# A change to a kernel

A Trainium2 kernel in raw Bass. Each change is traced through the code before it is run; then its result is given, and at the end why.

## The inputs

From the reference program:

~~~python
kernel_name = 'mk_perceiver_d1_seqx_r4_670a15'
~~~

The reference program's inputs, by name, type and shape:

~~~text
x: float32 [4, 256, 256]
ctx_1024: float32 [4, 4096, 256]
L0_xattn_w1_w: float32 [256, 256]
L0_xattn_w1_b: float32 [256]
L0_xattn_w2_w: float32 [256, 512]
L0_xattn_w2_b: float32 [256]
L0_attn_q_w: float32 [256, 256]
L0_attn_q_b: float32 [256]
L0_attn_k_w: float32 [256, 256]
L0_attn_k_b: float32 [256]
L0_attn_v_w: float32 [256, 256]
L0_attn_v_b: float32 [256]
L0_attn_o_w: float32 [256, 256]
L0_attn_o_b: float32 [256]
L0_ffn_gate_w: float32 [8, 256]
L0_ffn_wg: float32 [8, 1024, 256]
L0_ffn_wu: float32 [8, 1024, 256]
L0_ffn_wd: float32 [8, 256, 1024]
~~~

## The kernel

This version passes the check below. Parts that the changes do not touch are left out, as marked.

~~~python
import concourse.bass as bass
from concourse import mybir
from contextlib import ExitStack
F32 = mybir.dt.float32
F32R = mybir.dt.float32r
I32 = mybir.dt.int32
BF16 = mybir.dt.bfloat16
ALU = mybir.AluOpType
ACT = mybir.ActivationFunctionType
X_AXIS = mybir.AxisListType.X
P = 128
BATCH, NTOK, D = 4, 256, 256
# ... lines 13 to 17 left out
DC = D // P
KT = KEYS // P
BANK = 512
# ... lines 21 to 25 left out
HEADS, DH, WIN = 16, 16, 64
HPC = P // DH
KEY0 = [0, P - WIN]
STRIPS = 3
UNITS = [(t, hc) for t in range(2) for hc in range(DC)]
QUAD = 32
QUADS = P // QUAD
SIDES = 2
GROUPS = SIDES
WORK = [(b, u) for b in range(BATCH) for u in range(len(UNITS))]
LOOK = 3
GROUP0 = [GROUPS * n for n in range(len(WORK) + 1)]
E, INNER, TOPK = 8, 1024, 2
# ... lines 39 to 50 left out
KEPT = STRIPS * HEADS * QUAD
# ... lines 52 to 56 left out
ROWS_HEADS = [len(UNITS), 2 * len(UNITS), 3 * len(UNITS), len(WORK) - 2, len(WORK)]
# ... lines 58 to 61 left out
SETUP_AT, SETUP_BANK = CHUNKS - 3, [6, 7, 3, 3]
LATE_STATS, LATE_ROOT, LATE_NORM, LATE_TURN, LATE_COPY = 4, 10, [9, 11], 12, 14
FIRST_AT, SECOND_AT = [1, 2, 3, 5], [4, 6, 7, 8]
# ... lines 65 to 70 stand in the diff
PARTS = 3
FILL_AT = {0: (2, 0), 1: (2, 1), 2: (1, 2), 3: (1, 3), 5: (3, 0), 6: (3, 1), 7: (2, 2), 8: (2, 3), 9: (3, 2), 10: (3, 3)}
FILL_ORDER = [(0, 0), (0, 1), (0, 2), (0, 3), (1, 0), (1, 1)] + list(FILL_AT.values())
# ... lines 74 to 79 left out
def perceiver(nc, x, ctx, ctx_cols, first_weights, w2_b, second_weights, third_weights, o_b, up_weights, down_weights, out):
    stack = ExitStack()
    with stack:
        def sb(name, cols, dt=F32):
            return stack.enter_context(nc.sbuf_tensor(name, [P, cols], dt))
        def sem(name):
            return stack.enter_context(nc.semaphore(name))
# ... lines 87 to 90 left out
        region_w = sb("region_w", RAW * DC * BANK)
# ... lines 92 to 100 left out
        raw = [region_w[:, n * DC * BANK:(n + 1) * DC * BANK].rearrange("p (c n) -> p c n", c=DC) for n in range(RAW)]
        xn01 = [scores[s][:, (CHUNKS - 1) * BANK:].rearrange("p (t d) -> p t d", t=TPB) for s in range(2)]
        qT_f, k_side_f, v_wide_f, sl0, sl1, sl2, sl3 = cut(region_a, [DC * TOK, SIDES * DC * TOK, BATCH * KEPT] + [HPC * P] * 4)
        qT = qT_f.rearrange("p (c n) -> p c n", c=DC)
        k_side = k_side_f.rearrange("p (a c n) -> p a c n", a=SIDES, c=DC)
        local = [s.rearrange("p (h k) -> p h k", h=HPC) for s in (sl0, sl1, sl2, sl3)]
        _, pT_f, _, headsT_f = cut(region_s, [TILES * D, 4 * BANK, DC * TOK, DC * TOK])
        pT = pT_f.rearrange("p (r k n) -> p r k n", r=4, k=TPG)
        v_wide = v_wide_f.rearrange("p (t h n) -> p t h n", t=BATCH * STRIPS, h=HEADS)
        headsT = headsT_f.rearrange("p (c n) -> p c n", c=DC)
# ... lines 111 to 115 left out
        x3n = x3n_f.rearrange("p (t d) -> p t d", t=TILES)
        place_row = place_row_f.bitcast(BF16).rearrange("p (i r) -> p i r", i=PICKS)
# ... lines 118 to 123 stand in the diff
        xr_t = sb("residual", TILES * D)
        xr = xr_t[:, :].rearrange("p (t d) -> p t d", t=TILES)
# ... lines 126 to 131 left out
        wide_parts = two_parts("wide", (SPLIT + 1) * DC * BANK)
        turned_parts = two_parts("turned", 2 * BANK)
        ctxT_hi, ctxT_lo = [t[:, 0:SPLIT * DC * BANK].rearrange("p (r c n) -> p r c n", r=SPLIT, c=DC) for t in wide_parts]
        val_hi, val_lo = [t[:, 0:SPLIT * DC * BANK].rearrange("p (r k d) -> p r k d", r=VALS, k=PAIR) for t in wide_parts]
        late_rows = sb("late_rows", TPB * D)[:, :].rearrange("p (t d) -> p t d", t=TPB)
        xn = [*xn01, late_rows, late_rows]
        bf_hi, bf_lo = [t[:, SPLIT * DC * BANK:].rearrange("p (n c k) -> p n c k", n=2, c=DC) for t in wide_parts]
        pT_hi, pT_lo = [t[:, :].rearrange("p (r k n) -> p r k n", r=2, k=PAIR) for t in turned_parts]
        w_hi, w_lo = [t[:, 0:RING * DC * BANK].rearrange("p (r c n) -> p r c n", r=RING, c=DC) for t in wide_parts]
# ... lines 141 to 143 left out
        qwT, kwT, vwT, owT, gwT, qbc, kbc, vbc = cut(third_sb, [DC * D] * 4 + [DC * E] + [DC] * 3)
        qwT, kwT, vwT, owT, gwT = [part.rearrange("p (c n) -> p c n", c=DC) for part in (qwT, kwT, vwT, owT, gwT)]
        gate = sb("centred_gate", DC * E)[:, :].rearrange("p (c e) -> p c e", c=DC)
        even_share, gate_mean = sb("even_share", P), sb("gate_mean", E)
        ident = sb("ident", P)
# ... lines 149 to 158 left out
        head_rows = sb("head_rows", HPC)
# ... lines 160 to 162 left out
        obr = sb("ob_rows", D)
# ... lines 164 to 172 left out
        linv = sb("inv_sums", TPB)
        oT_t = sb("cross_outT", DC * NTOK)[:, :]
# ... lines 175 to 182 stand in the diff
        level = sb("level_with_top", TILES * E)[:, :].rearrange("p (t e) -> p t e", t=TILES)
        nth = sb("choices", TOPK * BLOCKS * E, BF16)[:, :].rearrange("p (n t e) -> p n t e", n=TOPK, t=BLOCKS)
# ... lines 185 to 206 left out
        psum = stack.enter_context(nc.psum_tensor("psum", [P, 8 * BANK], F32))
        bank = [psum[:, n * BANK:(n + 1) * BANK] for n in range(8)]
        mean_sum = bank[6][:, BANK - E:BANK]
# ... lines 210 to 212 left out
        first_loaded, b2_loaded, second_loaded, third_loaded = sem("first_loaded"), sem("b2_loaded"), sem("second_loaded"), sem("third_loaded")
        ob_loaded = sem("ob_loaded")
# ... lines 215 to 221 left out
        queries_high, queries_ready = sem("queries_high"), sem("queries_ready")
# ... lines 223 to 231 left out
        shifting, bias2_ready = sem("shifting"), sem("bias2_ready")
        rstd_ready, x2_turned, x2T_ready, biased = sem("rstd_ready"), sem("x2_turned"), sem("x2T_ready"), sem("biased")
# ... lines 234 to 240 stand in the diff
        p3_done, p3_act = sem("p3_done"), sem("p3_act")
        gate_centred, behind_scaled = sem("gate_centred"), sem("behind_scaled")
# ... lines 243 to 271 left out
        def seen_scores():
            return psum[:, 0:QUADS * BANK].rearrange("p (j n) -> p j n", j=QUADS)[:, :, 0:SIDES * P].rearrange(
                "p j (a k) -> p j a k", a=SIDES)
        def values_of(b, a, strips):
            return v_wide[:, b * STRIPS:(b + 1) * STRIPS][:, strips, a::SIDES, a * DH:(a + 1) * DH]
# ... lines 277 to 300 left out
        def over_keys(cols):
            return cols.rearrange("p (h a) -> p h a", a=1).broadcast_to([P, HPC, P])
# ... lines 303 to 305 left out
        def _(sp):
# ... lines 307 to 326 left out
            sp.dma_start(b2r[:, :], w2_b.rearrange("(a n) -> a n", a=1).broadcast_to([P, D])).then_inc(b2_loaded, 16)
# ... lines 328 to 335 left out
            sp.dma_start(third_sb, third_weights).then_inc(third_loaded, 16)
            sp.dma_start(obr[:, :], o_b.rearrange("(a n) -> a n", a=1).broadcast_to([P, D])).then_inc(ob_loaded, 16)
# ... lines 338 to 374 left out
            sp.wait_ge(local_done, len(WORK))
            load_up(0)
            sp.wait_ge(localpv_done, 2 * len(UNITS))
            load_up(1)
            sp.wait_ge(localpv_done, 3 * len(UNITS))
# ... lines 380 to 382 left out
            sp.wait_ge(localpv_done, len(WORK))
# ... lines 384 to 401 left out
        def _(pool):
# ... lines 403 to 406 left out
            nc.gpsimd.memset(ident[:, :], 0.0).then_inc(pool_step, 1)
# ... lines 408 to 450 left out
            nc.gpsimd.affine_select(out=head_rows[:, :], in_=head_rows[:, :], compare_op=ALU.is_ge, fill=0.0, base=0,
                                    pattern=[[-DH, HPC]], channel_multiplier=1).then_inc(pool_step, 1)
            pool.wait_ge(pool_step, 8)
            for t in range(TPB):
                nc.gpsimd.affine_select(out=mask[t][:, :], in_=mask[t][:, :], compare_op=ALU.is_ge, fill=MASKED, base=WIN - t * P + KEY0[t],
                                        pattern=[[1, P]], channel_multiplier=-1).then_inc(consts, 1)
            nc.gpsimd.affine_select(out=head_rows[:, :], in_=head_rows[:, :], compare_op=ALU.is_ge, fill=0.0, base=DH - 1,
                                    pattern=[[DH, HPC]], channel_multiplier=-1).then_inc(consts, 1)
            pool.wait_ge(consts, N_CONST)
            pool.wait_ge(first_consts, 3)
            nc.gpsimd.tensor_copy(mask[1][WIN:P, :], mask[0][WIN:P, :]).then_inc(pool_step, 1)
            pool.wait_ge(pool_step, 9)
            nc.gpsimd.tensor_copy(ident_b[:, :], ident[:, :]).then_inc(masks_ready, 1)
            for t in range(TPB):
                nc.gpsimd.tensor_copy(mask_b[t][:, :].rearrange("p (a k) -> p a k", a=SIDES),
                                      mask[t][:, :].rearrange("p (a k) -> p a k", a=1).broadcast_to([P, SIDES, P])).then_inc(masks_ready, 1)
            def root(rows, at, done):
                two = slice(2 * rows, 2 * rows + 2)
                pool.wait_ge(var_ready, at)
                nc.gpsimd.tensor_tensor(sd[:, two], mv[:, two, 1], eps_c[:, :].broadcast_to([P, 2]), ALU.add).then_inc(sd_ready, 1)
                pool.wait_ge(sd_ready, at)
                nc.gpsimd.tensor_tensor(rstd[:, two], sd[:, two], minus_half[:, :].broadcast_to([P, 2]), ALU.pow).then_inc(rstd_ready, 1)
                pool.wait_ge(rstd_ready, done)
            def root_second(b):
                two = slice(2 * b, 2 * b + 2)
                root(b, SECOND_AT[b], ROOT_SECOND[b])
                nc.gpsimd.tensor_tensor(shift[:, two], mv[:, two, 0], rstd[:, two], ALU.mult).then_inc(shifting, 1)
                pool.wait_ge(shifting, b + 1)
                nc.gpsimd.tensor_tensor(shift[:, two], zeros[:, 0:2], shift[:, two], ALU.subtract).then_inc(bias2_ready, 1)
# ... lines 480 to 486 stand in the diff
            def add_b2(b):
                part = xr[:, b * TPB:(b + 1) * TPB, :]
                pool.wait_ge(b2_loaded, 16)
                pool.wait_ge(xn_ready, FIRST_AT[b] * TPB)
                nc.gpsimd.tensor_tensor(part, part, b2r[:, :].rearrange("p (a d) -> p a d", a=1).broadcast_to([P, TPB, D]),
                                        ALU.add).then_inc(b2_added, 1)
# ... lines 493 to 520 left out
                        root(b + 2, FIRST_AT[b + 2], ROOT_FIRST[b + 2])
                    if b < 2 and g == PAIRS - 1:
                        add_b2(b + 2)
# ... lines 524 to 531 stand in the diff
                    pool.wait_ge(heads_ready, GATE_MEAN + 1)
                    nc.gpsimd.tensor_tensor(gate, gwT, gate_mean[:, :].rearrange("p (a e) -> p a e", a=1).broadcast_to([P, DC, E]),
                                            ALU.subtract).then_inc(gate_centred, 1)
                if n == LAST_BIAS:
                    rows_biased(BATCH - 1)
            pool.indirect_dma_start(out=xg[AHEAD - 1], out_offset=None, in_=up_weights.rearrange("e m p (a n) -> (e m p a) n", n=D),
                                    in_offset=bass.IndirectOffsetOnAxis(ap=spare_i[:, 0:1], axis=0)).then_inc(spare_gathered, 16)
            for s in range(2):
                pool.wait_ge(rstd3_ready, s + 1)
                for t in range(*LAST_ROWS[s]):
                    nc.gpsimd.tensor_scalar(x3n[:, t, :], xr[:, t, :], mv[:, t, 0:1], rstd[:, t:t + 1],
                                            ALU.subtract, ALU.mult).then_inc(x3_ready[s], 1)
            def gather_rows(j):
# ... lines 545 to 547 left out
                pool.indirect_dma_start(
                    out=xg[n], out_offset=None,
                    in_=x3_dram, in_offset=bass.IndirectOffsetOnAxis(ap=token[:, j:j + 1], axis=0)).then_inc(xg_loaded[n], 16)
            def store_results(j):
# ... lines 552 to 558 left out
                nc.gpsimd.tensor_tensor(pool_pause[:, 0:1], zeros[:, 0:1], zeros[:, 0:1], ALU.add).then_inc(paused, 1)
                pool.indirect_dma_start(
                    out=sum_dram, out_offset=bass.IndirectOffsetOnAxis(ap=token[:, j:j + 1], axis=0),
                    in_=yt[n], in_offset=None, compute_op=ALU.add).then_inc(y_stored[n], 16)
            pool.wait_ge(rstd3_ready, len(LAST_ROWS))
            pool.wait_ge(behind_ready, 1)
            nc.gpsimd.tensor_tensor(behind[:, :], behind[:, :], rstd[:, :], ALU.mult).then_inc(behind_scaled, 1)
# ... lines 566 to 578 left out
            for n in range(SLOT_TILES - ADDED):
                pool.indirect_dma_start(
                    out=back[n], out_offset=None,
                    in_=sum_dram, in_offset=bass.IndirectOffsetOnAxis(ap=token[:, ADDED + n:ADDED + n + 1], axis=0)).then_inc(rows_back[n], 16)
# ... lines 583 to 593 left out
        def _(act):
            def deviation(s):
                two = slice(2 * s, 2 * s + 2)
                act.wait_ge(var_ready, FIRST_AT[s])
                nc.scalar.activation(sd[:, two], mv[:, two, 1], ACT.Sqrt, bias=eps_c[:, :]).then_inc(sd_ready, 1)
            def copy(dst, src):
                return nc.scalar.activation(dst, src, ACT.Copy)
            def setup_copy(b):
                act.wait_ge(setup_turned, b + 1)
                copy(xnT[:, :, b * NTOK:(b + 1) * NTOK], bank[SETUP_BANK[b]].rearrange("p (c n) -> p c n", c=DC)).then_inc(setup_out, 1)
            def queries_high_part(b):
                act.wait_ge(queries_done, b + 1)
                for kc in range(DC):
                    nc.scalar.activation(bf_hi[:, b % 2, kc], bank[2 + kc][:, 0:NTOK], ACT.Identity,
                                         bias=b1c[:, kc:kc + 1]).then_inc(queries_high, 1)
# ... lines 609 to 614 left out
            def rows_normed(b):
                act.wait_ge(bias2_ready, b + 1)
                for t in range(TPB):
                    at = b * TPB + t
                    nc.scalar.activation(x2n[:, t, :], xr[:, at, :], ACT.Identity, bias=shift[:, at:at + 1], scale=rstd[:, at:at + 1]).then_inc(xn_ready, 1)
            def rows_turned(b):
                act.wait_ge(x2_turned, b + 1)
                copy(x2nT[:, :, b * NTOK:(b + 1) * NTOK], bank[7].rearrange("p (c n) -> p c n", c=DC)).then_inc(x2T_ready, 1)
            for i in range(BATCH // 2):
                for n in range(2):
                    b = i * 2 + n
                    def ctx_out(ch):
# ... lines 627 to 632 left out
                        copy(ctxT_hi[:, at % SPLIT], raw[at % RAW]).then_inc(ctxT_high, 1)
# ... lines 634 to 644 left out
                    def values_high(g):
                        value_room(act, b, g)
                        act.wait_ge(ctx_loaded[n][g // 4], (b // 2) * 16 + 16)
                        copy(val_hi[:, value_slot(b, g)], ctx_sb[n][:, g * PAIR:(g + 1) * PAIR, :]).then_inc(val_high_act, 1)
# ... lines 649 to 666 left out
                    for g in range(PAIRS):
                        act.wait_ge(probs_turned, b * PAIRS + g + 1 + FIRST)
                        act.wait_ge(pv_done, b * PAIRS + max(g - 1, 0) + FIRST)
                        copy(pT_hi[:, g % 2], probs_bank(g).rearrange("p (k n) -> p k n", k=PAIR)).then_inc(probsT_high, 1)
# ... lines 671 to 683 left out
            def project_out(b, f):
                act.wait_ge(proj_done, FILL_ORDER.index((b, f)) + 1)
                cols = slice(b * NTOK, (b + 1) * NTOK)
                for c in range(DC):
                    part = bank[7][:, c * NTOK:(c + 1) * NTOK]
                    if f == 0:
                        last = nc.scalar.activation(qT[:, c, cols], part, ACT.Identity, bias=qbc[:, c:c + 1])
                    elif f == 1:
                        for a in range(SIDES):
                            last = nc.scalar.activation(k_side[:, a, c, cols], part, ACT.Identity, bias=kb_side[a][:, c:c + 1],
                                                        scale=side[:, a:a + 1])
                    else:
                        act.wait_ge(zeroed, 2)
                        strips, width = ((slice(0, STRIPS, 2), BANK), (slice(1, 2), D))[f - 2]
                        last = copy(values_of(b, c, strips), values_from(bank[7][:, 0:width], c))
                last.then_inc(proj_out, 1)
            def local_softmax(n):
                b, u = WORK[n]
                act.wait_ge(less_max, n + 1)
                nc.scalar.activation(local[u], local[u], ACT.Exp, scale=float(DH) ** -0.5).then_inc(local_exp, 1)
            def local_evict(n):
                b, u = WORK[n]
                for g in range(GROUPS):
# ... lines 707 to 721 stand in the diff
                nc.scalar.activation(sd[:, part], mv[:, part, 1], ACT.Sqrt, bias=eps_c[:, :]).then_inc(sd3_ready, 1)
            def rows_turned3(s):
                t0, t1 = LAST_ROWS[s]
                act.wait_ge(p3_done, s + 1)
                copy(xrT[:, :, t0 * P:t1 * P], bank[ROWS_BANK[s]][:, 0:DC * (t1 - t0) * P].rearrange("p (c n) -> p c n", c=DC)).then_inc(p3_act, 1)
            def high(k):
# ... lines 728 to 730 left out
                copy(w_hi[:, k % RING], group_of(k)).then_inc(high_ready, 1)
            local_softmax(0)
            project_out(1, 0)
            local_softmax(1)
            project_out(1, 1)
# ... lines 736 to 746 stand in the diff
                    rows_turned3(0)
                if n + LOOK < len(WORK):
                    local_softmax(n + LOOK)
                if n + LOOK == len(WORK) - 1:
                    nc.scalar.activation(act_pause[:, 2:3], zeros[:, 0:1], ACT.Sqrt)
                if n == LAST_TURN:
                    rows_turned(BATCH - 1)
                if n in FILL_AT:
# ... lines 755 to 761 stand in the diff
            rows_turned3(2)
            act.wait_ge(bias3_ready, 1)
            nc.scalar.activation(x3n[:, 4, :], xr[:, 4, :], ACT.Identity, bias=shift[:, 4:5], scale=rstd[:, 4:5]).then_inc(x3_ready[2], 1)
# ... lines 765 to 767 left out
            nc.scalar.activation(x3n[:, 5, :], xr[:, 5, :], ACT.Identity, bias=shift[:, 5:6], scale=rstd[:, 5:6]).then_inc(x3_ready[2], 1)
            high(1)
            nc.scalar.activation(act_pause[:, 3:4], zeros[:, 0:1], ACT.Exp)
            def tile_step(j):
# ... lines 772 to 775 left out
                nc.scalar.activation(silu[n][:, 0:BANK], bank[0], ACT.Silu).then_inc(silu_ready, 1)
                act.wait_ge(g_done, j * 2 + 2)
                nc.scalar.activation(silu[n][:, BANK:INNER], bank[1], ACT.Silu).then_inc(silu_ready, 1)
# ... lines 779 to 786 left out
            def tile_hidT(j, n):
                for half in range(2):
                    act.wait_ge(hid_turned, j * 2 + half + 1)
                    copy(hidT[n][:, half * BANK:(half + 1) * BANK], bank[4 + half]).then_inc(hidT_ready, 1)
# ... lines 791 to 798 left out
        def _(dve):
# ... lines 800 to 811 left out
            def normalise(s, rows=None):
# ... lines 813 to 818 left out
                for t in rows or range(2 * s, 2 * s + 2):
                    nc.vector.tensor_scalar(xn[s][:, t - 2 * s, :], xr[:, t, :], mv[:, t, 0:1], rstd[:, t:t + 1],
                                            ALU.subtract, ALU.mult).then_inc(xn_ready, 1)
# ... lines 822 to 824 left out
            def key_sides():
                dve.wait_ge(third_loaded, 16)
                then(nc.vector.tensor_reduce(side[:, :], head_rows[:, :].rearrange("p (j a) -> p a j", a=SIDES), axis=X_AXIS, op=ALU.add))
                for a in range(SIDES):
                    for c in range(DC):
                        nc.vector.tensor_tensor(kb_side[a][:, c:c + 1], kbc[:, c:c + 1], side[:, a:a + 1], ALU.mult).then_inc(sides_ready, 1)
                dve.wait_ge(sides_ready, SIDES * DC)
            def first_queries():
                dve.wait_ge(proj_done, 1)
                for c in range(DC):
                    last = nc.vector.tensor_scalar(qT[:, c, 0:NTOK], bank[2][:, c * NTOK:(c + 1) * NTOK], qbc[:, c:c + 1], None, ALU.add)
                last.then_inc(proj_out, 1)
            def first_keys():
                dve.wait_ge(proj_done, 2)
                for a in range(SIDES):
                    for c in range(DC):
                        last = nc.vector.tensor_scalar(k_side[:, a, c, 0:NTOK], bank[3][:, c * NTOK:(c + 1) * NTOK], kbc[:, c:c + 1], side[:, a:a + 1],
                                                       ALU.add, ALU.mult)
# ... lines 843 to 850 left out
            def local_max(n):
                b, u = WORK[n]
                dve.wait_ge(local_done, n + 1)
# ... lines 854 to 868 stand in the diff
                    def ctx_low(b, ch):
                        at = b * CHUNKS + ch
# ... lines 871 to 881 left out
                    def outputs(b):
                        dve.wait_ge(fused_done, b + 1)
                        dve.wait_ge(b2_added, b + 1)
                        for t in range(TPB):
                            part = xr[:, b * TPB + t, :]
                            last = nc.vector.scalar_tensor_tensor(out=part, in0=bank[6 + t][:, 0:D], scalar=linv[:, t:t + 1], in1=part,
                                                                  op0=ALU.mult, op1=ALU.add)
                        last.then_inc(rest_added, 1)
                        dve.wait_ge(rest_added, b + 1)
                        for t in range(TPB):
                            part = xr[:, b * TPB + t, :]
                            last = nc.vector.tensor_tensor(part, part, bank[6 + t][:, D:2 * D], ALU.add)
# ... lines 894 to 897 left out
                    def queries_low(b):
                        for kc in range(DC):
                            dve.wait_ge(queries_high, b * DC + kc + 1)
                            last = nc.vector.scalar_tensor_tensor(out=bf_lo[:, b % 2, kc], in0=bank[2 + kc][:, 0:NTOK],
                                                                  scalar=b1c[:, kc:kc + 1], in1=bf_hi[:, b % 2, kc].bitcast(F32),
                                                                  op0=ALU.add, op1=ALU.subtract)
                        last.then_inc(queries_ready, 1)
# ... lines 905 to 909 left out
                    for ch in range(CHUNKS):
# ... lines 911 to 913 left out
                        if b == 0 and ch < ACT_EVICTS:
                            dve.wait_ge(scores_out, (ch + 1) * TPB + FIRST)
                            both = region_s[:, :].rearrange("p (t k) -> p t k", t=TPB)[:, :, ch * BANK:(ch + 1) * BANK]
                            then(nc.vector.tensor_reduce(cmax[:, :, ch], both, axis=X_AXIS, op=ALU.max))
                        for t in range(TPB if b > 0 or ch >= ACT_EVICTS else 0):
                            dve.wait_ge(scores_done, b * (CHUNKS * TPB) + (ch * TPB + t + 1) + FIRST)
                            nc.vector.tensor_scalar(scores[t][:, ch * BANK:(ch + 1) * BANK], score_bank(ch, t), float(D) ** -0.5, LOWEST, ALU.mult, ALU.max,
                                                    accum_out=cmax[:, t, ch:ch + 1]).then_inc(scores_out, 1)
                            if ch == CHUNKS - 1:
                                dve.wait_ge(scores_out, b * (CHUNKS * TPB) + ch * TPB + t + 1 + FIRST)
                                nc.vector.tensor_reduce(nmax[:, t:t + 1], cmax[:, t, :], axis=X_AXIS, op=ALU.max, negate=True).then_inc(max_ready, 1)
# ... lines 925 to 936 left out
                    for g in range(PAIRS):
# ... lines 938 to 943 left out
                            dve.wait_ge(x_loaded[b + 2], 16)
                            statistics(range((b + 2) * TPB, (b + 3) * TPB))
# ... lines 946 to 951 stand in the diff
                            first_queries()
                        if b == BATCH - 1 and g == 2:
# ... lines 954 to 961 left out
                    then(nc.vector.tensor_reduce(lsum[:, :], lpart, axis=X_AXIS, op=ALU.add))
                    then(nc.vector.reciprocal(linv[:, :], lsum[:, :]))
                    dve.wait_ge(pv_done, b * PAIRS + PAIRS + FIRST)
                    for c in range(DC):
                        last = nc.vector.tensor_copy(oT[:, c, :], bank[6 + c][:, 0:NTOK])
# ... lines 967 to 970 left out
            def output(s):
# ... lines 972 to 975 left out
                nc.vector.tensor_tensor(part, part, bank[ROWS_BANK[s]][:, 0:(t1 - t0) * D].rearrange("p (t d) -> p t d", t=t1 - t0),
                                        ALU.add).then_inc(heads_added, 1)
                dve.wait_ge(heads_added, s + 1)
                statistics(range(t0, t1))
            def inverse_root(s):
                part = slice(*LAST_ROWS[s])
                dve.wait_ge(sd3_ready, s + 1)
                nc.vector.reciprocal(rstd[:, part], sd[:, part]).then_inc(rstd3_ready, 1)
            def normalise_rows(s):
                inverse_root(s)
                dve.wait_ge(rstd3_ready, s + 1)
                for t in range(*LAST_ROWS[s]):
                    nc.vector.tensor_scalar(x3n[:, t, :], xr[:, t, :], mv[:, t, 0:1], rstd[:, t:t + 1],
                                            ALU.subtract, ALU.mult).then_inc(x3_ready[s], 1)
# ... lines 990 to 992 left out
            for n in range(len(WORK)):
                if n + 1 < len(WORK):
# ... lines 995 to 1000 stand in the diff
                dve.wait_ge(high_ready, k + 1)
# ... lines 1002 to 1009 stand in the diff
            inverse_root(2)
            dve.wait_ge(rstd3_ready, 3)
            part = slice(*LAST_ROWS[2])
            nc.vector.scalar_tensor_tensor(out=shift[:, part], in0=mv[:, part, 0], scalar=-1.0, in1=rstd[:, part],
                                           op0=ALU.mult, op1=ALU.mult).then_inc(bias3_ready, 1)
# ... lines 1015 to 1019 left out
            def over_e(col):
                return col[:, :].rearrange("p (t a) -> p t a", a=1).broadcast_to([P, TILES, E])
            ranked = priority[:, :].rearrange("p (a e) -> p a e", a=1).broadcast_to([P, TILES, E])
            for n in range(TOPK):
                left = (seen, less_top)[n]
                then(nc.vector.tensor_reduce(top[n][:, :], left, axis=X_AXIS, op=ALU.max))
                then(nc.vector.tensor_tensor(level, left, over_e(top[n]), ALU.is_equal))
                then(nc.vector.tensor_tensor(level, level, ranked, ALU.mult))
                then(nc.vector.tensor_reduce(winner[n][:, :], level, axis=X_AXIS, op=ALU.max))
                nc.vector.tensor_tensor(nth[:, n, 0:TILES, :], ranked, over_e(winner[n]), ALU.is_equal).then_inc(picks_ready, 1)
                dve.wait_ge(picks_ready, n + 1)
                if n == 0:
                    then(nc.vector.scalar_tensor_tensor(out=less_top, in0=nth[:, 0, 0:TILES, :], scalar=LOWEST, in1=seen, op0=ALU.mult, op1=ALU.add))
# ... lines 1033 to 1036 left out
            def over_t(cols):
                return cols.rearrange("p (a e) -> p a e", a=1).broadcast_to([P, TILES, E])
            then(nc.vector.tensor_tensor(started, counts.rearrange("p (e a) -> p e a", a=1).broadcast_to([P, E, E]),
                                         steps[:, :].rearrange("p (a k) -> p a k", a=1).broadcast_to([P, E, E]), ALU.is_gt))
            nc.vector.tensor_tensor(level, ranks, over_t(first_slot[:, :]), ALU.add)
            then(nc.vector.tensor_reduce(need[:, 0:E], started, axis=X_AXIS, op=ALU.add))
            then(nc.vector.tensor_tensor(weighed, need[:, :].rearrange("p (a f) -> p a f", a=1).broadcast_to([P, E, E + 1]), lower_i, ALU.mult))
            then(nc.vector.tensor_reduce(more_at[:, :], weighed, axis=X_AXIS, op=ALU.add))
            then(nc.vector.scalar_tensor_tensor(out=past_first, in0=ranks, scalar=float(P), in1=over_t(more_at[:, :]), op0=ALU.is_ge, op1=ALU.mult))
            then(nc.vector.tensor_tensor(level, level, past_first, ALU.add))
# ... lines 1047 to 1064 left out
            nc.vector.tensor_tensor(pairs(place_tile[:, :, 2], PICKS), is_tile, per_pick(tile_of_token, EVEN), ALU.mult).then_inc(tiles_placed, 1)
# ... lines 1066 to 1076 left out
            nc.vector.tensor_tensor(token[:, :], beside[:, :], found[:, 1], ALU.add).then_inc(tokens_ready, 1)
# ... lines 1078 to 1096 left out
            def tile_y(j, n):
# ... lines 1098 to 1102 left out
                if j < SLOT_TILES - 1:
                    nc.vector.tensor_scalar(yt[n], bank[6][:, 0:D], weight[:, j:j + 1], None, ALU.mult).then_inc(y_ready, 1)
                else:
                    dve.wait_ge(shared_added, 1)
                    nc.vector.scalar_tensor_tensor(out=yt[n], in0=bank[0][:, 0:D], scalar=weight[:, j:j + 1], in1=back[1],
                                                   op0=ALU.mult, op1=ALU.add).then_inc(y_ready, 1)
            tile_xgT(0, 0)
            dve.wait_ge(weights_found, 1)
            nc.vector.tensor_reduce(weight[:, :], bank[6][:, 0:PARTS * EVEN].rearrange("p (v j) -> p j v", v=PARTS)[:, 0:SLOT_TILES],
                                    axis=X_AXIS, op=ALU.add).then_inc(tokens_ready, 1)
            for j in range(SLOT_TILES):
# ... lines 1114 to 1127 left out
                if j == 2:
                    nc.vector.tensor_copy(before_last[:, :], token[:, ADDED:ADDED + 1])
                    nc.vector.tensor_copy(last_tokens, token[:, ADDED + 1:ADDED + 2].broadcast_to([P, P])).then_inc(tokens_wide, 1)
# ... lines 1131 to 1135 left out
                if j == 1:
                    then(nc.vector.tensor_tensor(begun, more_start, more_at[:, 1:E].rearrange("p (a e) -> p a e", a=1).broadcast_to([P, MORE, E - 1]),
                                                 ALU.is_ge))
                    with nc.allow_low_precision(reason="a count up to 7"):
                        nc.vector.tensor_reduce(owner[:, :], begun, axis=X_AXIS, op=ALU.add).then_inc(owner_ready, 1)
            dve.wait_ge(y_ready, ADDED + 1)
            dve.wait_ge(rows_back[0], 16)
            nc.vector.tensor_tensor(back[0], yt[ADDED % 2], back[0], ALU.add).then_inc(rows_added, 1)
            dve.wait_ge(rows_back[1], 16)
            dve.wait_ge(shared_done, 1)
            nc.vector.tensor_tensor(back[1], back[1], bank[7][:, 0:D], ALU.add).then_inc(shared_added, 1)
            tile_y(SLOT_TILES - 1, 0)
        @block.tensor
        def _(pe):
# ... lines 1150 to 1195 left out
            def local_score(n):
                b, u = WORK[n]
                t, hc = UNITS[u]
# ... lines 1199 to 1215 left out
            for i in range(BATCH // 2):
                for n in range(2):
                    b = i * 2 + n
                    def score(ch):
                        if ch == 0:
                            pe.wait_ge(queries_ready, b + 1)
# ... lines 1222 to 1250 left out
                    def turn_probs(g):
# ... lines 1252 to 1255 left out
                        for k in range(PAIR):
                            for t in range(TPB):
                                at = k * NTOK + t * P
                                last = turn(probs_bank(g)[:, at:at + P], scores[t][:, (g * PAIR + k) * P:(g * PAIR + k + 1) * P])
                        last.then_inc(probs_turned, 1)
                    def weigh(g):
                        pe.wait_ge((val_low_pool, val_low_dve)[g % 2], b * (PAIRS // 2) + g // 2 + 1)
                        pe.wait_ge(probsT_ready, b * PAIRS + g + 1 + FIRST)
                        for k in range(PAIR):
                            for c in range(DC):
                                for m, (v, p) in enumerate(((val_lo, pT_hi), (val_hi, pT_lo), (val_hi, pT_hi))):
                                    last = nc.tensor.matmul(bank[6 + c][:, 0:NTOK], v[:, value_slot(b, g), k, c * P:(c + 1) * P], p[:, g % 2, k, :],
# ... lines 1268 to 1279 left out
                    turn_probs(0)
                    turn_probs(1)
# ... lines 1282 to 1287 stand in the diff
                        project(0, 0, bank[2])
# ... lines 1289 to 1294 stand in the diff
                        if b == BATCH - 1 and g == 4:
                            pe.wait_ge(proj_out, 1)
# ... lines 1297 to 1307 left out
            def local_turn(n, g):
                b, u = WORK[n]
                at = GROUP0[n] + g
                if at > 1:
                    pe.wait_ge(localT_ready, at - 1)
                for k, h in blocks(u, g):
                    last = turn(bank[4 + at % 2][:, k * P:(k + 1) * P], local[u][:, h, :])
                last.then_inc(local_turned, 1)
            def local_weigh(n):
                b, u = WORK[n]
                t, hc = UNITS[u]
                if n > 0:
                    pe.wait_ge(heads_ready, n)
# ... lines 1321 to 1325 left out
                for strip, lo, hi in ([(0, 0, P)] if t == 0 else [(1, 0, WIN), (2, WIN, P)]):
                    for g in range(GROUPS):
                        at = GROUP0[n] + g
                        pe.wait_ge(localT_ready, at + 1)
# ... lines 1330 to 1336 stand in the diff
                    pe.wait_ge(proj_out, FILL_ORDER.index((b, f)))
                project(b, f, bank[7])
# ... lines 1339 to 1343 left out
            def output_rows(s):
                pe.wait_ge(heads_ready, ROWS_HEADS[s])
                if s == 0:
                    pe.wait_ge(proj_out, BATCH * len(FILLS))
                else:
                    pe.wait_ge(less_max, len(WORK))
                t0, t1 = LAST_ROWS[s]
                for t in range(t0, t1):
                    for c in range(DC):
                        last = nc.tensor.matmul(bank[ROWS_BANK[s]][:, (t - t0) * D:(t - t0 + 1) * D], headsT[:, c, t * P:(t + 1) * P],
                                                owT[:, c, :], start=c == 0, stop=c == DC - 1)
                last.then_inc(p2c_done, 1)
            def rows_turn3(s):
                t0, t1 = LAST_ROWS[s]
                pe.wait_ge(heads_added, s + 1)
                for c in range(DC):
                    for t in range(t0, t1):
# ... lines 1361 to 1373 stand in the diff
                if n > 0:
                    local_weigh(n - 1)
# ... lines 1376 to 1380 left out
                if n == len(WORK) - 5:
                    output_rows(0)
                if n == len(WORK) - 2:
# ... lines 1384 to 1386 left out
            local_weigh(len(WORK) - 1)
# ... lines 1388 to 1502 left out
def kernel(**inputs):
# ... lines 1504 to 1509 left out
    def bias(name):
# ... lines 1511 to 1536 left out
~~~

## The check

Each version is built for the chip and then run in the instruction-level simulator with its race detector on. The run must end, and the outputs must be finite and agree with the reference within bounds. A version can fail by a data race, a semaphore race, a deadlock, NaN or inf, wrong values, a read of memory that it has not written, or a refusal by the build. The simulator fills memory that was never written with NaN and refuses most reads of bytes that still belong to an earlier tile.

## Change 1, to the kernel above

~~~diff
--- before.py
+++ after.py
@@ -65,6 +65,7 @@
 ROOT_FIRST, ROOT_SECOND = [0, 1, 2, 4], [3, 5, 6, 7]
 ACT_EVICTS = CHUNKS - 1
 NORM_SECOND = 5
+V_BIAS = 8
 RAW, SPLIT, VALS = 6, 3, 6
 ON_POOL = [[], [2, 4, 6], [2, 4, 6], [2, 4, 6]]
 TURN_FREE = [14, 16, 12]
@@ -118,6 +119,10 @@
         xrT = xrT_f.rearrange("p (c n) -> p c n", c=DC)
         hid = [xrT_f[:, n * INNER:(n + 1) * INNER] for n in range(2)]
         *xg, hidT0, hidT1, yt0, yt1, silu0, silu1 = cut(region_w, [D] * AHEAD + [INNER] * 2 + [D] * 2 + [INNER] * 2)
+        half_sums = silu0[:, 0:BANK].rearrange("p (h k) -> p h k", h=HPC)
+        quarter_sums = [silu0[:, BANK + n * P * DC:BANK + (n + 1) * P * DC].rearrange("p (h k) -> p h k", h=HPC) for n in range(2)]
+        inv_wide = silu1[:, 0:P]
+        inv_rows = [silu1[:, (1 + n) * P:(2 + n) * P] for n in range(2)]
         hidT, yt, silu = [hidT0, hidT1], [yt0, yt1], [silu0, silu1]
         _, last_tokens, same = cut(region_w, [RAW * DC * BANK - 2 * P, P, P])
         before_last = sb("tokens_before_last", 1)
@@ -175,8 +180,8 @@
         oT = oT_t.rearrange("p (c n) -> p c n", c=DC)
         x2n = oT_t.rearrange("p (t d) -> p t d", t=TPB)
         x2nT = xnT
-        hmax, hsum, hinv = [sb(name, len(UNITS) * HPC)[:, :].rearrange("p (u h) -> p u h", u=len(UNITS))
-                            for name in ("head_max", "head_sum", "head_inv")]
+        hmax, hsum = [sb(name, len(UNITS) * HPC)[:, :].rearrange("p (u h) -> p u h", u=len(UNITS))
+                            for name in ("head_max", "head_sum")]
         pause, kb_side = sb("pause", 1), [sb(f"kb_side{a}", DC) for a in range(SIDES)]
         act_pause, pool_pause = sb("act_pause", 5), sb("pool_pause", PAIRS)
         less_top = sb("logits_below_top", TILES * E)[:, :].rearrange("p (t e) -> p t e", t=TILES)
@@ -234,7 +239,9 @@
         zeroed = sem("zeroed")
         masks_ready, sides_ready = sem("masks_ready"), sem("sides_ready")
         local_done, row_max, less_max, local_exp = sem("local_done"), sem("row_max"), sem("less_max"), sem("local_exp")
-        row_sum, inv_ready, normed = sem("row_sum"), sem("inv_ready"), sem("normed")
+        row_sum, inv_ready = sem("row_sum"), sem("inv_ready")
+        halved, quartered, inv_copied = sem("halved"), sem("quartered"), sem("inv_copied")
+        v_bias_done, row_bias_ready = sem("v_bias_done"), sem("row_bias_ready")
         local_turned, localT_ready, localpv_done = sem("local_turned"), sem("localT_ready"), sem("localpv_done")
         heads_ready = sem("heads_ready")
         p2c_done, heads_added, sd3_ready, rstd3_ready = sem("p2c_done"), sem("heads_added"), sem("sd3_ready"), sem("rstd3_ready")
@@ -480,7 +487,7 @@
             def rows_biased(b):
                 part = xr[:, b * TPB:(b + 1) * TPB, :]
                 if b == 0:
-                    pool.wait_ge(ob_loaded, 16)
+                    pool.wait_ge(row_bias_ready, 1)
                 pool.wait_ge(xn_ready, SECOND_AT[b] * TPB)
                 nc.gpsimd.tensor_tensor(part, part, obr[:, :].rearrange("p (a d) -> p a d", a=1).broadcast_to([P, TPB, D]),
                                         ALU.add).then_inc(biased, 1)
@@ -524,8 +531,14 @@
             pool.wait_ge(pv_done, BATCH * PAIRS + FIRST)
             nc.gpsimd.memset(v_wide_f[:, KEPT:], 0.0).then_inc(zeroed, 1)
             for n, (b, u) in enumerate(WORK):
-                pool.wait_ge(inv_ready, n + 1)
-                nc.gpsimd.tensor_tensor(local[u], local[u], over_keys(hinv[:, u, :]), ALU.mult).then_inc(normed, 1)
+                pool.wait_ge(local_exp, n + 1)
+                if n > 0:
+                    pool.wait_ge(quartered, n)
+                nc.gpsimd.tensor_tensor(half_sums, local[u][:, :, 0:WIN], local[u][:, :, WIN:P], ALU.add).then_inc(halved, 1)
+                pool.wait_ge(halved, n + 1)
+                if n > 1:
+                    pool.wait_ge(row_sum, n - 1)
+                nc.gpsimd.tensor_tensor(quarter_sums[n % 2], half_sums[:, :, 0:QUAD], half_sums[:, :, QUAD:WIN], ALU.add).then_inc(quartered, 1)
                 if n == LAST_ROOT:
                     root_second(BATCH - 1)
                 if n == GATE_CENTRED:
@@ -707,15 +720,12 @@
                     at = GROUP0[n] + g
                     act.wait_ge(local_turned, at + 1)
                     copy(pT[:, at % 4], bank[4 + at % 2].rearrange("p (k n) -> p k n", k=TPG)).then_inc(localT_ready, 1)
-            def local_out(n):
-                b, u = WORK[n]
-                t, hc = UNITS[u]
+            def local_inverse(n):
                 act.wait_ge(localpv_done, n + 1)
-                last = nc.scalar.activation(headsT[:, hc, b * NTOK + t * P:b * NTOK + (t + 1) * P], bank[6][:, 0:P], ACT.Identity,
-                                            bias=vbc[:, hc:hc + 1])
+                last = copy(inv_wide, bank[6][:, P:2 * P])
                 if n == GATE_MEAN:
                     last = copy(gate_mean[:, :], mean_sum)
-                last.then_inc(heads_ready, 1)
+                last.then_inc(inv_copied, 1)
             def root3(s):
                 part = slice(*LAST_ROWS[s])
                 act.wait_ge(var_ready, 2 * DUOS + s + 1)
@@ -736,11 +746,10 @@
             local_softmax(2)
             for n in range(len(WORK)):
                 local_evict(n)
+                if n > 0:
+                    local_inverse(n - 1)
                 if n == len(WORK) - 2:
                     root3(0)
-                if n > 0:
-                    local_out(n - 1)
-                if n == len(WORK) - 2:
                     root3(1)
                     act.wait_ge(up_loaded[0], 16)
                     high(0)
@@ -755,7 +764,7 @@
                     project_out(*FILL_AT[n])
                 if n == LAST_NORM:
                     rows_normed(BATCH - 1)
-            local_out(len(WORK) - 1)
+            local_inverse(len(WORK) - 1)
             root3(2)
             rows_turned3(1)
             root3(3)
@@ -854,15 +863,24 @@
                 nc.vector.tensor_reduce(hmax[:, u, :], seen_scores(), axis=X_AXIS, op=ALU.max).then_inc(row_max, 1)
                 if n >= len(UNITS):
                     dve.wait_ge(local_turned, GROUP0[n - len(UNITS) + 1])
+                    dve.wait_ge(halved, n - len(UNITS) + 1)
                 dve.wait_ge(row_max, n + 1)
                 nc.vector.tensor_tensor(by_quad(local[u]), seen_scores(), by_quad(over_keys(hmax[:, u, :])),
                                         ALU.subtract).then_inc(less_max, 1)
             def local_sum(n):
                 b, u = WORK[n]
-                dve.wait_ge(local_exp, n + 1)
-                nc.vector.tensor_reduce(hsum[:, u, :], local[u], axis=X_AXIS, op=ALU.add).then_inc(row_sum, 1)
+                dve.wait_ge(quartered, n + 1)
+                nc.vector.tensor_reduce(hsum[:, u, :], quarter_sums[n % 2], axis=X_AXIS, op=ALU.add).then_inc(row_sum, 1)
                 dve.wait_ge(row_sum, n + 1)
-                nc.vector.reciprocal(hinv[:, u, :], hsum[:, u, :]).then_inc(inv_ready, 1)
+                if n > 1:
+                    dve.wait_ge(localpv_done, n - 1)
+                nc.vector.reciprocal(inv_rows[n % 2].rearrange("p (h a) -> p h a", h=HPC),
+                                     hsum[:, u, :].rearrange("p (h a) -> p h a", a=1).broadcast_to([P, HPC, DH])).then_inc(inv_ready, 1)
+            def local_out(n):
+                b, u = WORK[n]
+                t, hc = UNITS[u]
+                dve.wait_ge(inv_copied, n + 1)
+                nc.vector.tensor_tensor(headsT[:, hc, b * NTOK + t * P:b * NTOK + (t + 1) * P], bank[6][:, 0:P], inv_wide, ALU.mult).then_inc(heads_ready, 1)
             for i in range(BATCH // 2):
                 for n in range(2):
                     b = i * 2 + n
@@ -946,6 +964,10 @@
                         if b < 2 and g in LATE_NORM:
                             at = (b + 2) * TPB + LATE_NORM.index(g)
                             normalise(b + 2, range(at, at + 1))
+                        if b == 0 and g == V_BIAS + 2:
+                            dve.wait_ge(v_bias_done, 1)
+                            dve.wait_ge(ob_loaded, 16)
+                            nc.vector.tensor_tensor(obr[:, :], obr[:, :], bank[2][:, 0:D], ALU.add).then_inc(row_bias_ready, 1)
                         if b == 2 and g == 10:
                             key_sides()
                         if b == BATCH - 1 and g == 1:
@@ -995,6 +1017,8 @@
                     local_sum(n + 1)
                 if n + LOOK < len(WORK):
                     local_max(n + LOOK)
+                if 0 < n < len(WORK) - 1:
+                    local_out(n - 1)
                 if n == 0:
                     statistics(range(TILES - TPB, TILES))
             def low(k):
@@ -1002,8 +1026,10 @@
                 nc.vector.tensor_tensor(w_lo[:, k % RING], group_of(k), w_hi[:, k % RING].bitcast(F32), ALU.subtract).then_inc(low_ready, 1)
             output(0)
             output(1)
+            local_out(len(WORK) - 2)
             inverse_root(0)
             output(2)
+            local_out(len(WORK) - 1)
             inverse_root(1)
             output(3)
             low(0)
@@ -1282,6 +1308,8 @@
                     pe.wait_ge(scores_out, (b + 1) * (TPB * CHUNKS) - TPB + FIRST)
                     if b + 1 < BATCH:
                         pe.wait_ge(setup_out, b + 2)
+                        if b == 1:
+                            pe.wait_ge(row_bias_ready, 1)
                         queries(b + 1)
                     else:
                         pe.wait_ge(third_loaded, 16)
@@ -1289,6 +1317,12 @@
                         project(0, 1, bank[3])
                     for g in range(PAIRS):
                         weigh(g)
+                        if b == 0 and g == V_BIAS:
+                            pe.wait_ge(third_loaded, 16)
+                            pe.wait_ge(queries_ready, 2)
+                            for c in range(DC):
+                                last = nc.tensor.matmul(bank[2][:, 0:D], vbc[:, c:c + 1].broadcast_to([P, P]), owT[:, c, :], start=c == 0, stop=c == DC - 1)
+                            last.then_inc(v_bias_done, 1)
                         if b < 2 and g == LATE_TURN:
                             pe.wait_ge(queries_ready, b + 2)
                             setup_turn(b + 2)
@@ -1330,7 +1364,8 @@
                         for k, h in blocks(u, g):
                             last = nc.tensor.matmul(bank[6][k * QUAD:(k + 1) * QUAD, lo:hi], v_wide[:, b * STRIPS + strip, hc * HPC + h, :],
                                                     pT[:, at % 4, k, lo:hi], start=g == 0, stop=g == GROUPS - 1)
-                last.then_inc(localpv_done, 1)
+                pe.wait_ge(inv_ready, n + 1)
+                nc.tensor.matmul(bank[6][:, P:2 * P], inv_rows[n % 2], ident[:, :], start=True, stop=True).then_inc(localpv_done, 1)
             def project_next(b, f):
                 pe.wait_ge(x2T_ready, b + 1)
                 if (b, f) != (1, 0):
@@ -1361,13 +1396,13 @@
                         last = turn(bank[ROWS_BANK[s]][:, (c * (t1 - t0) + t - t0) * P:(c * (t1 - t0) + t - t0 + 1) * P], xr[:, t, c * P:(c + 1) * P])
                 last.then_inc(p3_done, 1)
             for n in range(len(WORK)):
-                pe.wait_ge(normed, n + 1)
-                local_turn(n, 0)
-                local_turn(n, 1)
                 if n + LOOK < len(WORK):
                     if WORK[n + LOOK][1] == 0:
                         pe.wait_ge(proj_out, FILL_ORDER.index((WORK[n + LOOK][0], 1)) + 1)
                     local_score(n + LOOK)
+                pe.wait_ge(local_exp, n + 1)
+                local_turn(n, 0)
+                local_turn(n, 1)
                 if n == len(WORK) - LOOK:
                     output_rows(1)
                     output_rows(2)
~~~

### Trace

1. Hunks in order.
- `V_BIAS = 8`.
- New views on `silu0`/`silu1`: `half_sums`, `quarter_sums`, `inv_wide`, `inv_rows`.
- `hinv` is dropped. Semaphore `normed` goes; `halved`, `quartered`, `inv_copied`, `v_bias_done`, `row_bias_ready` come.
- `rows_biased` waits on `row_bias_ready`.
- Pool now sums halves and quarters instead of scaling.
- ACT `local_out` becomes `local_inverse`, and root3(0) moves below it.
- DVE: `local_max` gains a `halved` wait, `local_sum` reads quarters and writes `inv_rows`, and `local_out` multiplies into `headsT`. `obr` gets a term from bank 2.
- PE: a `row_bias_ready` wait at b == 1, a bias matmul at b 0, g 8, an inverse matmul into bank 6 columns 128:256, and `local_score` ahead of the turns.

2. Shapes. `half_sums` is 8 x 64 = 512 columns. The quarters are 8 x 32 = 256 columns each, at 512:768 and 768:1024, which fills INNER = 1024. `inv_wide` is 0:128 of `silu1`, and `inv_rows` are 128:256 and 256:384. Every one is written before its first read: Pool half then quarter, DVE reciprocal, ACT copy. Nothing new is allocated.

3. Is the algebra kept? The reciprocal writes inv[q, h*16+a] from `hsum[:, u, :]` broadcast to [P, 8, 16]. The matmul with `ident` gives inv_rows.T, so row h*16+a, column q, which is the layout of bank 6 columns 0:P. The sum covers keys 0:64 + 64:128, then 32 + 32, then a reduce of 32, so all 128 keys. The value bias commutes with weights that sum to 1. `vbc[:, c]` broadcast over 128 stationary columns against `owT[:, c, :]` puts sum_k vb[k]·ow[k, n] on every row, which is added to `obr`. The values agree.

4. Does `start=True` of the inverse matmul damage the PV sum? The Trainium skill's PSUM page says that it clears bits over the bank, not data. It is issued after both PV groups have ended, so nothing accumulates afterwards. `mean_sum` at 504:512 keeps its data too. At t = 1, strip 2 already clears strip 1's bits in the same way. Closed by program order on PE.

5. Bank 6 among three engines, item n. PE increments `localpv_done` on the inverse matmul. ACT copies after `localpv_done, n + 1`, DVE multiplies after `inv_copied, n + 1`, and PE writes again after `heads_ready, n`. ACT's next write of `inv_wide` follows `localpv_done` n+2, which is behind `heads_ready` n+1, so the write after read on `inv_wide` is closed. At GATE_MEAN the increment sits on the second ACT copy; ACT is strict FIFO, so the first copy precedes it.

6. Scratch reuse. `half_sums`: Pool waits `quartered, n` before overwriting and `halved, n + 1` before reading, so the Q7 cores are ordered. `quarter_sums[n % 2]`: Pool waits `row_sum, n - 1`, meaning items 0..n-2 have been reduced. `inv_rows[n % 2]`: DVE waits `localpv_done, n - 1`, so matmul n-2 is done. `local[u]`: item m waits `local_turned` 2(m-3) and `halved` m-3, covering both readers of item m-4. With m = 4 these are 2 and 1.

7. Does region_w still hold live data? Pool's loop follows `pv_done, BATCH * PAIRS + FIRST`, and DVE's and ACT's new writes hang on `quartered` or `localpv_done`, so they follow it. Raw context is finished by then. The `silu` writes come in tile_step, after routing, and routing needs the heads.

8. Cycle check, middle trip n = 6.
- PE: score(9) needs `less_max` 9 (DVE trip 5), turns of 6 need `local_exp` 7 (ACT trip 3), and weigh(5) needs `heads_ready` 5 (local_out(4), DVE trip 5) and `inv_ready` 6 (local_sum(5), DVE trip 4).
- DVE: local_sum(7) needs `quartered` 8 and `localpv_done` 6, the latter from PE's weigh(5) in trip 6, whose needs are met by DVE trip 5. local_max(9) needs score(9). local_out(5) needs ACT's inverse(5) in trip 6 after evict(6).
- No edge goes forward.

First trip: local_sum(1) needs `quartered` 2, with no `row_sum` wait for n = 0 or 1.

9. The tail. ACT trip 14 does inverse(13), then root3(0) and root3(1), which need DVE `output(0)` and `output(1)`. DVE trip 14 does local_out(13) and trip 15 skips it, so both outputs follow freely: `p2c_done` comes from PE trips 11 and 13. output_rows(2) needs `heads_ready` 12, from DVE trip 12. local_out(14) then waits inverse(14) in ACT trip 15, and PE's weigh(14) needs only `heads_ready` 14. local_out(15) follows output(2). Skipping trip 15 is what avoids a cycle with root3.

10. Pool side jobs now feed DVE through `quartered`. root_second(3) waits `var_ready` 8, from DVE's `statistics` in trip 0, behind local_sum(1), which needs Pool item 1. LAST_ROOT = 0 would therefore stop. Likewise the gate centring waits `heads_ready, GATE_MEAN + 1`, from DVE trip GATE_MEAN + 1, after local_sum(GATE_MEAN + 2), so GATE_CENTRED must be at least GATE_MEAN + 2. The definitions of LAST_ROOT, GATE_MEAN and GATE_CENTRED are left out, so no failure is established.

11. Bias at b 0. PE after weigh(8) waits `third_loaded` and `queries_ready, 2`, so batch 1's queries have been read out of bank 2. DVE at g 10 waits `v_bias_done` and `ob_loaded`, then adds. setup_turn(2) at g 12 uses bank 3. queries(2) at b == 1 waits `row_bias_ready`. Is DVE at g 10 ahead of anything that weigh(8) needs? The printed order only requires probsT for g = 8; the low-part call site is left out. Pool reads `obr` only after `row_bias_ready`. The third load is printed before the `ob_loaded` load in SP order; the lines between are left out. The score banks are left out as well.

12. Operands. `ident`, `inv_rows`, `vbc` and `owT` are used as fp32. A DVE multiply with one PSUM input and one SBUF input is legal. Pool touches SBUF only. The inverse output of 128 columns stays in one bank.

13. Weighing. Every printed hazard has a wait, and the tail was arranged with the new DVE dependency in mind. The riskiest new access is `inv_wide`, written by ACT and read by DVE; `dve.wait_ge(inv_copied, n + 1)` and PE's `heads_ready` wait close it. The remaining doubt is the hang of step 10, which needs unseen constants. The forecast is a pass, with a deadlock as the main alternative.

Verdict before the run: it passes the check (chance of passing: 70 in 100).

### Result

The version passed the check. It also gave the right result on a Trainium2 chip.

## Why change 1 passed

A near version deadlocked:

~~~text
DeadlockException: Deadlock detected!
simulate(): machine quiescent with 32 timeline(s) still parked — deadlock:
  core 0 I-1138: parked on SemWait { wait: SyncWait { sync_type: semaphore, id: 186, ant_name: Some("rstd3_ready"), wait_mode: sem_ge_imm, wait_value: Some(1), wait_reg: None }, receive_overhead_ns: 35 }
  core 0 I-147: parked on SemWait { wait: SyncWait { sync_type: semaphore, id: 184, ant_name: Some("heads_added"), wait_mode: sem_ge_imm, wait_value: Some(2), wait_reg: None }, receive_overhead_ns: 0 }
[cut]
~~~

From that version to this one:

~~~diff
--- before.py
+++ after.py
@@ -747,9 +747,8 @@
             for n in range(len(WORK)):
                 local_evict(n)
-                if n == len(WORK) - 2:
-                    root3(0)
                 if n > 0:
                     local_inverse(n - 1)
                 if n == len(WORK) - 2:
+                    root3(0)
                     root3(1)
                     act.wait_ge(up_loaded[0], 16)
@@ -1019,9 +1018,8 @@
                 if n + LOOK < len(WORK):
                     local_max(n + LOOK)
-                if n > 0:
+                if 0 < n < len(WORK) - 1:
                     local_out(n - 1)
                 if n == 0:
                     statistics(range(TILES - TPB, TILES))
-            local_out(len(WORK) - 1)
             def low(k):
                 dve.wait_ge(high_ready, k + 1)
@@ -1029,6 +1027,8 @@
             output(0)
             output(1)
+            local_out(len(WORK) - 2)
             inverse_root(0)
             output(2)
+            local_out(len(WORK) - 1)
             inverse_root(1)
             output(3)
~~~

The easiest place to break was the tail. The new `local_out` makes DVE wait on ACT's `inv_copied`, while ACT's `root3` waits on `var_ready` from DVE's `output`.

In the near version ACT trip 14 ran `root3(0)` before `local_inverse(13)`. `root3(0)` needs `output(0)`, which follows the DVE loop. DVE trip 14 ran `local_out(13)`, which waits `inv_copied` 14, an increment behind `root3(0)`. That is a cycle.

Moving `root3(0)` alone would not be enough. `root3(1)` needs `output(1)`, which stood behind `local_out(14)`, and that needs `local_inverse(14)` in ACT trip 15, after `root3(1)`. So `if 0 < n < len(WORK) - 1:` skips DVE trip 15, and `local_out(len(WORK) - 2)` comes after `output(1)`.

The message fits: `rstd3_ready` 1 is never reached, since `inverse_root(0)` follows the outputs, and `heads_added` 2 needs `output(1)`. The excerpt names waits, not engines; the first is likely Pool's wait before `x3n`. The full cycle is read from the code. The deciding rule, also from the code, is that each engine's waits stand in its own stream's order.

The trace in hindsight. The forecast was right. Step 9 decided it: inverse(13) before both roots on ACT, the skip of DVE trip 15, and `local_out(14)` after both outputs; this is the cycle in which the near version stopped. Its numbers recount: `output_rows(0)` in PE trip 11, `output_rows(2)` in trip 13, `heads_ready` 12 from DVE trip 12. Two details are wrong, and neither changes the forecast. Step 9 says that weigh(14) needs only `heads_ready` 14, but it also waits `localT_ready` and `inv_ready` 15, which ACT's evict(14) and DVE trip 13 supply. Step 11 says that lines between the third load and the `ob_loaded` load are left out, but the two are printed as adjacent lines.

Step 10 left LAST_ROOT, GATE_MEAN and GATE_CENTRED open as unseen; the pass settles that they do not deadlock. Step 11 rested partly on left-out score banks and call sites, and step 8's `less_max` 9 for score(9) on left-out lines; the pass settles these in the simulator, and the right result was also seen on a chip. Step 13 ranked `inv_wide` riskiest, though the tail was nearer to failure.

To carry over. When a change moves a per-item step to another engine, run the last trips of each engine's stream by hand, and check that no wait stands ahead of an increment that the awaited engine itself needs first.
